# A change to a kernel

A Trainium2 kernel in Tile for eight cores. Each change is traced through the code before it is run; then its result is given, and at the end why.

## The inputs

From the reference program:

~~~python
kernel_name = 'mk_adaln_d1_jaxref_r8_40161d'
_drawn_inputs = setup_float32
def setup_float32(seed: int=0):
    np.random.seed(seed)
    _w = jnp.asarray
    def _L0_attn_setup():
        import jax, jax.numpy as jnp
        import numpy as np
        B, L, E, H = (4, 128, 128, 16)
        D = E // H
        SPARSITY = 0.4
        NEG_INF = jnp.float32(-1e+30)
        key = jax.random.key(0)
        ks = jax.random.split(key, 8)
        s = 0.02
        return {'hidden_states': jax.random.normal(ks[0], (B, L, E), jnp.float32), 'qkv_w': jax.random.normal(ks[1], (3 * E, E), jnp.float32) * s, 'qkv_b': jax.random.normal(ks[2], (3 * E,), jnp.float32) * s, 'r_w1': jax.random.normal(ks[3], (E // 4, E), jnp.float32) * s, 'r_b1': jax.random.normal(ks[4], (E // 4,), jnp.float32) * s, 'r_w2': jax.random.normal(ks[5], (H, E // 4), jnp.float32) * s, 'r_b2': jax.random.normal(ks[6], (H,), jnp.float32) * s}
    _L0_attn_in = _L0_attn_setup()
    def _L0_ffn_setup():
        import jax, jax.numpy as jnp
        import numpy as np
        B, T, D, E = (4, 128, 128, 8)
        HD = 4 * D
        key = jax.random.key(0)
        k1, k2, k3, k4 = jax.random.split(key, 4)
        std = 0.5 * D ** (-0.5)
        bound = 3.0 ** 0.5 * std
        x = jax.random.normal(k1, (B, T, D), dtype=jnp.float32)
        router_w = jax.random.normal(k2, (E, D), dtype=jnp.float32) * 0.02
        expert_fc = jax.random.uniform(k3, (E, D, HD), dtype=jnp.float32, minval=-bound, maxval=bound)
        expert_proj = jax.random.normal(k4, (E, D, HD), dtype=jnp.float32) * 0.02
        return {'x': x, 'router_w': router_w, 'expert_fc': expert_fc, 'expert_proj': expert_proj}
    _L0_ffn_in = _L0_ffn_setup()
    _L0_c = _w((lambda *s: np.random.randn(*s).astype(np.float32) * 0.05)(1, 128))
    _L0_wmod = _w((lambda *s: np.random.randn(*s).astype(np.float32) * 0.05)(128, 6 * 128) * 128 ** (-0.5))
    _d = {'L0_attn_hidden_states': _L0_attn_in['hidden_states'], 'L0_attn_qkv_w': _L0_attn_in['qkv_w'], 'L0_attn_qkv_b': _L0_attn_in['qkv_b'], 'L0_attn_r_w1': _L0_attn_in['r_w1'], 'L0_attn_r_b1': _L0_attn_in['r_b1'], 'L0_attn_r_w2': _L0_attn_in['r_w2'], 'L0_attn_r_b2': _L0_attn_in['r_b2'], 'L0_ffn_router_w': _L0_ffn_in['router_w'], 'L0_ffn_expert_fc': _L0_ffn_in['expert_fc'], 'L0_ffn_expert_proj': _L0_ffn_in['expert_proj'], 'L0_c': _L0_c, 'L0_wmod': _L0_wmod}
    _x0 = _d['L0_attn_hidden_states']
    _d['L0_attn_hidden_states'] = jax.random.normal(jax.random.fold_in(jax.random.key(0), 1), (1, 2048, 128), dtype=_x0.dtype)
    del _x0
    return _d
def setup_float32(seed=0):
    import zlib
    import numpy as np
    out = dict(_drawn_inputs(seed))
    spreads = {}
    factors = {'L0_attn_qkv_w': 8.0,
     'L0_attn_qkv_b': 8.0,
     'L0_attn_r_w1': 8.0,
     'L0_attn_r_b1': 8.0,
     'L0_attn_r_w2': 8.0}
    for name, (base, spread) in spreads.items():
        noise = np.random.default_rng([zlib.crc32(name.encode()), seed]).standard_normal(out[name].shape)
        drawn = base * np.exp(spread * noise) if base else spread * noise
        out[name] = jnp.asarray(drawn.astype(out[name].dtype))
    for name, factor in factors.items():
        out[name] = (out[name] * factor).astype(out[name].dtype)
    return out
def setup_inputs():
    return {k: jnp.asarray(v).astype(jnp.bfloat16) for k, v in setup_float32(0).items()}
~~~

## The kernel

This version passes the check below. Parts that the changes do not touch are left out, as marked.

~~~python
from concourse import bass, mybir
from concourse.kernels.custom_comms.mesh import (
    tile_mesh_allgather_device,
    tile_mesh_alltoall_device,
)
FP = mybir.dt.float32
BF = mybir.dt.bfloat16
I32 = mybir.dt.int32
U32 = mybir.dt.uint32
OP = mybir.AluOpType
AF = mybir.ActivationFunctionType
AX = mybir.AxisListType
GROUPS = [list(range(8))]
K_KEEP = 819
SL = 126
NCH = 13
LIM = 70.0
NBIG = 32
CEPS = 3.0 / (1 << 13)
UNIT = 33.0 / (1 << 22)
STEPS = [UNIT * 4096, UNIT * 64, UNIT]
N_DVE = [1344, 984, 860]
def input_shard_spec():
    c8 = ("core_a", "core_b", "hbm")
    return {"L0_attn_r_w2": (c8, None), "L0_attn_r_b2": (c8,)}
def kernel(tc, ins, outs):
    nc = tc.nc
    V, A, G, T, SP = nc.vector, nc.scalar, nc.gpsimd, nc.tensor, nc.sync
    x_d = ins["L0_attn_hidden_states"]
    out_d = outs[0]
    with tc.sbuf_pool(name="sb", bufs=1) as sb:
        def st(shape, dt, name):
            return sb.tile(shape, dt, name=name, tag=name)
        pidx = st([128, 1], FP, "pidx")
        G.iota(pidx[:], pattern=[[0, 1]], base=0, channel_multiplier=1, allow_small_or_imprecise_dtypes=True)
        col = st([128, 128], FP, "col")
        G.iota(col[:], pattern=[[1, 128]], base=0, channel_multiplier=0, allow_small_or_imprecise_dtypes=True)
        x_sb = st([128, 16, 128], BF, "x_sb")
        xv = x_d[0].rearrange("(p t) d -> p t d", t=16)
        ccol = st([128, 1], BF, "ccol")
        A.dma_start(out=ccol[:], in_=ins["L0_c"].rearrange("o d -> d o"))
        for i in range(4):
            (SP, A)[i % 2].dma_start(out=x_sb[:, 4 * i : 4 * i + 4, :], in_=xv[:, 4 * i : 4 * i + 4, :])
        wmod = st([128, 768], BF, "wmod")
        SP.dma_start(out=wmod[:], in_=ins["L0_wmod"][:, :])
        w1row = st([32, 128], BF, "w1row")
        SP.dma_start(out=w1row[:], in_=ins["L0_attn_r_w1"][:, :])
        w2T = st([64, 2], BF, "w2T")
        b1 = st([64, 1], BF, "b1")
        for i in range(2):
            SP.dma_start(out=w2T[32 * i : 32 * i + 32, :], in_=ins["L0_attn_r_w2"].rearrange("h k -> k h"))
            SP.dma_start(out=b1[32 * i : 32 * i + 32, :], in_=ins["L0_attn_r_b1"].rearrange("(r o) -> r o", o=1))
        b2 = st([128, 2], BF, "b2")
        SP.dma_start(out=b2[:], in_=ins["L0_attn_r_b2"].rearrange("(o h) -> o h", o=1).broadcast_to([128, 2]))
        pid = G.partition_id()
        wrow = st([48, 128], BF, "wrow")
        qkvw = ins["L0_attn_qkv_w"].rearrange("(b r) d -> b r d", b=3)
        brow = st([1, 48], BF, "brow")
        qkvb = ins["L0_attn_qkv_b"].rearrange("(o b r) -> o b r", o=1, b=3)
        for b in range(3):
            G.dma_start(out=wrow[16 * b : 16 * b + 16, :], in_=qkvw[b, bass.ds(pid * 16, 16), :])
        G.dma_start(out=brow[:].rearrange("o (b r) -> o b r", b=3), in_=qkvb[:, :, bass.ds(pid * 16, 16)])
        xmy = st([128, 2, 128], BF, "xmy")
        G.dma_start(out=xmy[:].unsqueeze(2), in_=x_d[0].rearrange("(p u r) d -> p u r d", u=2, r=8)[:, :, bass.ds(pid, 1), :])
        wga = st([128, 2, 9], BF, "wga")
        G.memset(wga[:], 0.0)
        G.dma_start(out=wga[:, :, 0:8], in_=ins["L0_wmod"][:, bass.ds(pid * 16 + 256, 16)].rearrange("p (h k) -> p h k", h=2))
        rwrow = st([8, 128], BF, "rwrow")
        SP.dma_start(out=rwrow[:], in_=ins["L0_ffn_router_w"][:, :])
        ms = tc.manual_schedule(engines={mybir.EngineType.PE, mybir.EngineType.Activation, mybir.EngineType.DVE, mybir.EngineType.Pool})
        ms.__enter__()
        ident = st([128, 128], BF, "ident")
        V.tensor_scalar(ident[:], col[:], pidx[:], None, op0=OP.is_equal)
        nident = st([128, 128], BF, "nident")
        le = st([128, 128], BF, "le")
        tri = st([128, 128], BF, "tri")
        V.tensor_scalar(tri[:], col[:], pidx[:], None, op0=OP.is_gt)
        V.tensor_scalar(le[:], col[:], pidx[:], None, op0=OP.is_le)
        V.tensor_scalar(nident[:], col[:], pidx[:], -1.0, op0=OP.is_equal, op1=OP.mult)
        mhalf = st([128, 1], FP, "mhalf")
        G.memset(mhalf[:], -0.5)
        wq_rep = st([128, 4, 32], BF, "wq_rep")
        G.memset(wq_rep[:], 0.0)
        bq_rep = st([1, 4, 32], BF, "bq_rep")
        G.memset(bq_rep[:], 0.0)
        onerow = st([1, 128], BF, "onerow")
        G.memset(onerow[:], 1.0)
        w2pad = st([64, 2, 2], BF, "w2pad")
        G.memset(w2pad[:], 0.0)
        madd = st([128, 4], FP, "madd")
        G.memset(madd[:], 0.0)
        G.memset(madd[:, 1:4:2], 1.0)
        zeros = st([128, 256], BF, "zeros")
        G.memset(zeros[:], 0.0)
        w2rep = st([64, 2, 2, 64], BF, "w2rep")
        scb = st([128, 2, 128], BF, "scb")
        b2h = st([128, 3], FP, "b2h")
        bkv_row = st([1, 2, 2, 8], BF, "bkv_row")
        flag = st([1, 1], I32, "flag")
        fc_sb = st([128, 8, 512], BF, "fc_sb")
        pjT = st([128, 4, 8, 128], BF, "pjT")
        offs = st([128, 3], FP, "offs")
        def constants_a():
            G.tensor_copy(bq_rep[:, :, 0:16], brow[:, 0:16].unsqueeze(1).broadcast_to([1, 4, 16]))
            G.tensor_copy(bkv_row[:], brow[:, 16:48].rearrange("p (v h d) -> p h v d", v=2, h=2))
            for i in range(2):
                G.tensor_copy(w2pad[32 * i : 32 * i + 32, i, :], w2T[32 * i : 32 * i + 32, :])
            G.tensor_copy(w2rep[:], w2pad[:].unsqueeze(3).broadcast_to([64, 2, 2, 64]))
            G.tensor_scalar(b2h[:, 0:2], b2[:], 0.5, None, op0=OP.mult)
            G.tensor_copy(b2h[0:64, 2:3], b2h[0:64, 0:1])
            G.tensor_copy(b2h[64:128, 2:3], b2h[64:128, 1:2])
            G.memset(pjT[0:1, 0, 0, 0:1], 0.0)
            G.memset(fc_sb[0:1, 0, 0:1], 0.0)
        ones = st([128, 128], BF, "ones")
# ... lines 115 to 134 left out
        def constants_b():
# ... lines 136 to 141 left out
            for q in range(3):
                G.memset(kc[:, q, :], 2.0 * K_KEEP - (2048.0 - N_DVE[q]))
            G.memset(kc[0:64, :, 1:2], 1.0e9)
            G.memset(kc[64:128, :, 0:1], 1.0e9)
# ... lines 146 to 172 left out
        s_key = st([128, 2048], FP, "s_key")
        s3 = st([128, 3, 2, 16], FP, "s3")
        mod = st([128, 4], FP, "mod")
        wall = st([128, 88], BF, "wall")
# ... lines 177 to 180 left out
        def kt_of(c, lo=0, hi=SL):
            i = max(q for q in range(4) if KT0[q] <= c)
            o = (c - KT0[i]) * SL
            return kTs[i][:, o + lo : o + hi]
# ... lines 185 to 187 left out
        with tc.psum_pool(name="psf", bufs=1) as pf:
            def ps(shape, dt, name, tag, bufs=1):
                return pf.tile(shape, dt, name=name, tag=tag, bufs=2 if tag in ("a", "t") else 1)
            pd = pxp.tile([128, 512], FP, name="pd", tag="p")
            def warm(n, src):
                for _ in range(n):
                    T.matmul(pd[:, 0 : src.shape[-1]], lhsT=ident[:], rhs=src, start=True, stop=True)
            th = st([128, 1], FP, "th")
            A.activation(th[:], ccol[:], AF.Tanh, scale=0.5)
# ... lines 197 to 200 left out
            def bn(t):
                V.bn_stats(stats[t // 8][:, t % 8, :], x_sb[:, t, :])
            def chain(g):
                s_, d_, v_, m_ = stats[g], dif[g], var[g], mean[g]
                V.tensor_tensor(d_[:], s_[:, :, 1], s_[:, :, 4], op=OP.subtract)
                V.tensor_tensor(m_[:], s_[:, :, 1], s_[:, :, 4], op=OP.add)
                yield
                V.tensor_tensor(v_[:], s_[:, :, 2], s_[:, :, 5], op=OP.add)
                V.tensor_tensor(d_[:], d_[:], d_[:], op=OP.mult)
                yield
                V.tensor_scalar(m_[:], m_[:], 0.5, None, op0=OP.mult)
                V.tensor_scalar(d_[:], d_[:], 0.25, 1e-5, op0=OP.mult, op1=OP.add)
                yield
# ... lines 214 to 219 left out
            def norm(t, eng):
                g, i = t // 8, t % 8
                o = xn[t // 4][:, t % 4, :]
                if eng is A:
                    A.activation(o, x_sb[:, t, :], AF.Identity, bias=nmr[g][:, i : i + 1], scale=rstd[g][:, i : i + 1])
                else:
                    eng.tensor_scalar(o, x_sb[:, t, :], mean[g][:, i : i + 1], rstd[g][:, i : i + 1], op0=OP.subtract, op1=OP.mult)
            pw1 = ps([128, 88], BF, "pw1", "a")
            pm = ps([128, 8], FP, "pm", "a")
            pzt = pxp.tile([128, 227], FP, name="pzt", tag="x")
# ... lines 230 to 243 left out
            next(ch)
            V.tensor_tensor(schl[:, 1:2], sc[:], schl[:, 0:1], op=OP.subtract)
            for n, k in enumerate((0, 1, 3, 4)):
                for u in range(2):
# ... lines 248 to 252 left out
            def tr(j):
                pts[j] = ps([128, 512], BF, "pt", "t")
                for i in range(4):
                    T.transpose(pts[j][:, 128 * i : 128 * i + 128], xn[j][:, i, :], ident[:])
            def ht(j):
                cs = slice(512 * j, 512 * j + 512)
                V.tensor_scalar(hT[:, cs], pts[j][:], mod[:, 1:2], mod[:, 0:1], op0=OP.mult, op1=OP.add)
            def hid(j):
                cs = slice(512 * j, 512 * j + 512)
                g, i = j // 2, j % 2
                if i == 0:
                    phs[g] = ps([64, 512], FP, "ph", "a")
                T.matmul(phs[g][32 * i : 32 * i + 32, :], lhsT=wall[:, 0:32], rhs=hT[:, cs], start=True, stop=True)
            def relu(g):
                A.activation(h1[:, g, :], phs[g][:], AF.Relu, bias=b1[:])
            def kq(j):
                for t in range(4 * j, 4 * j + 4):
                    T.matmul(pkv[:, t // 8, 48 * (t % 8) : 48 * (t % 8) + 48], lhsT=hT[:, 128 * t : 128 * t + 128], rhs=wkq[:], start=True, stop=True)
            def key(j):
                cs = slice(512 * j, 512 * j + 512)
                pz = pxp.tile([128, 512], FP, name="pz", tag="p") if j == 0 else ps([128, 512], FP, "pz", "a" if j == 1 else "t")
                T.matmul(pz[:], lhsT=w2rep[:, j % 2].rearrange("p a b -> p (a b)"), rhs=h1[:, j // 2, :], start=True, stop=True)
                A.activation(s_key[:, cs], pz[:], AF.Tanh, scale=0.5, bias=b2h[:, 2:3])
            def ktok(g):
                for k in range(4):
                    o = pzt[:, 16 * g : 16 * g + 16].rearrange("p (i k h) -> p i k h", i=2, k=4)[:, :, k, :]
                    T.matmul(o, lhsT=h1[:, g, 128 * k : 128 * k + 128], rhs=w2pad[:], start=True, stop=True)
            def biases():
                T.matmul(pzt[:, 32:33], lhsT=bq_rep[:].rearrange("p a b -> p (a b)"), rhs=onerow[:, 0:1], start=True, stop=True)
                T.matmul(pzt[:, 33:65], lhsT=onerow[:], rhs=bkv_row[:].rearrange("p a b c -> p (a b c)"), start=True, stop=True)
                T.matmul(pzt[:, 65:81], lhsT=onerow[:], rhs=brow[:, 0:16], start=True, stop=True)
                for u in range(2):
                    T.matmul(pzt[:, 81:99], lhsT=scb[:, u, :], rhs=wga[:].rearrange("p a b -> p (a b)"), start=u == 0, stop=u == 1)
                for u in range(2):
                    T.matmul(pzt[:, 99:227], lhsT=scb[:, u, :], rhs=wmod[:, 640:768], start=u == 0, stop=u == 1)
            def kvev(g):
                pv = pkv[:, g, 0:384].rearrange("p (t c) -> p t c", c=48)
                V.tensor_tensor(
                    kvr[:, :, 0:16, 8 * g : 8 * g + 8],
                    pv[:, :, 0:32].rearrange("p t (h c) -> p h c t", h=2),
                    bias[:, 1:33].rearrange("p (h c) -> p h c", h=2).unsqueeze(3).broadcast_to([128, 2, 16, 8]),
                    op=OP.add,
                )
            def qtev(g):
                pv = pkv[:, g, 0:384].rearrange("p (t c) -> p t c", c=48)
                V.tensor_tensor(qtk[:, 8 * g : 8 * g + 8, :], pv[:, :, 32:48], bias[:, 33:49].unsqueeze(1).broadcast_to([128, 8, 16]), op=OP.add)
            norm(0, V)
            norm(1, A)
            norm(2, V)
            norm(3, A)
            tr(0)
            warm(1, x_sb[:, 0:4, :].rearrange("p a b -> p (a b)"))
            T.transpose(pw1[:, 0:32], w1row[:], ident[0:32, 0:32])
            T.transpose(pw1[:, 32:80], wrow[:], ident[0:48, 0:48])
            T.transpose(pw1[:, 80:88], rwrow[:], ident[0:8, 0:8])
            constants_a()
            SP.dma_start(out=zq[:].rearrange("p (k t) a b -> p k (t a b)", k=8), in_=zeros[:].unsqueeze(1).broadcast_to([128, 8, 256]))
            SP.dma_start(out=kbuf[:].rearrange("p c a b -> p (c a b)").rearrange("p (k f) -> p k f", k=8), in_=zeros[0:SL, 0:208].unsqueeze(1).broadcast_to([SL, 8, 208]))
            SP.dma_start(out=fc_sb[:], in_=ins["L0_ffn_expert_fc"].rearrange("e d h -> d e h"))
            SP.dma_start_transpose(out=pjT[:].rearrange("p j e d -> p j (e d)"), in_=ins["L0_ffn_expert_proj"].rearrange("e d h -> (e d) h"))
            G.tensor_copy(scb[:], schl[:].unsqueeze(2).broadcast_to([128, 2, 128]))
            for t in range(13, 16):
                bn(t)
            ch = chain(1)
            next(ch)
            V.tensor_tensor(mod[:], pm[:, 0:4], madd[:], op=OP.add)
            next(ch)
            norm(4, A)
            next(ch)
            norm(5, A)
            A.copy(wall[:], pw1[:])
            next(ch)
            norm(7, A)
            norm(6, V)
            tr(1)
            warm(1, x_sb[:, 0:4, :].rearrange("p a b -> p (a b)"))
            next(ch)
            G.tensor_copy(wkq[:, 0:32].rearrange("p (h v d) -> p h v d", h=2, v=2), wall[:, 48:80].rearrange("p (v h d) -> p h v d", v=2, h=2))
            G.tensor_copy(wkq[:, 32:48], wall[:, 32:48])
            biases()
            ht(0)
            norm(9, A)
            norm(11, A)
            dmy = st([128, 1], FP, "dmy")
            A.activation(dmy[:], xn[2][:, 3, 0:1], AF.Tanh)
            hid(0)
            warm(1, x_sb[:, 0:4, :].rearrange("p a b -> p (a b)"))
            norm(8, V)
            norm(10, V)
            ht(1)
            tr(2)
            hid(1)
            warm(2, x_sb[:, 0:4, :].rearrange("p a b -> p (a b)"))
            norm(12, V)
            norm(13, V)
            norm(14, V)
            norm(15, V)
            ht(2)
            tr(3)
            relu(0)
            hid(2)
            key(0)
            ht(3)
            hid(3)
            V.tensor_copy(bias[:], pzt[:, 32:227])
            relu(1)
            key(1)
            kq(0)
            kq(1)
            kvev(0)
            qtev(0)
            key(2)
            key(3)
            kq(2)
            kq(3)
            ktok(0)
            ktok(1)
            constants_b()
            graw = bias[:, 49:195]
            gsg = st([128, 146], FP, "gsg")
            gng = st([128, 146], FP, "gng")
            G.tensor_scalar(gsg[:], graw, 0.0, 2.0, op0=OP.is_ge, op1=OP.mult)
            G.tensor_scalar(gsg[:], gsg[:], -1.0, None, op0=OP.add)
            G.tensor_tensor(gng[:], graw, gsg[:], op=OP.mult)
            G.tensor_copy(wq_rep[:, :, 0:16], wall[:, 32:48].unsqueeze(1).broadcast_to([128, 4, 16]))
            sq = [st([128, 16, 2, 8], BF, "sqq"), st([128, 2, 8, 16], BF, "sqk")]
            s4 = [st([128, 16, 2, 4], FP, "sq4"), st([128, 2, 4, 16], FP, "sk4")]
            s2 = [st([128, 16, 2, 2], FP, "sq2"), st([128, 2, 2, 16], FP, "sk2")]
            qn = st([128, 16, 2], FP, "qn")
            kn = st([128, 2, 16], FP, "kn")
            def squares(i):
                if i == 1:
                    G.tensor_tensor(sq[1][:], kvr[:, :, 0:8, :], kvr[:, :, 0:8, :], op=OP.mult)
                    G.tensor_tensor(s4[1][:], sq[1][:, :, 0:4, :], sq[1][:, :, 4:8, :], op=OP.add)
                    G.tensor_tensor(s2[1][:], s4[1][:, :, 0:2, :], s4[1][:, :, 2:4, :], op=OP.add)
                    G.tensor_tensor(kn[:], s2[1][:, :, 0, :], s2[1][:, :, 1, :], op=OP.add)
                    return
                for g in range(2):
                    ts = slice(8 * g, 8 * g + 8)
                    if g == 1:
                        G.tensor_scalar(gng[:], gng[:], 0.25, None, op0=OP.max)
                    G.tensor_tensor(sq[0][:, ts].rearrange("p t h d -> p t (h d)"), qtk[:, ts], qtk[:, ts], op=OP.mult)
                G.tensor_tensor(s4[0][:], sq[0][:, :, :, 0:4], sq[0][:, :, :, 4:8], op=OP.add)
                G.tensor_tensor(s2[0][:], s4[0][:, :, :, 0:2], s4[0][:, :, :, 2:4], op=OP.add)
                G.tensor_tensor(qn[:], s2[0][:, :, :, 0], s2[0][:, :, :, 1], op=OP.add)
            qm = st([128, 2], BF, "qm")
            qx = st([2, 1], FP, "qx")
            qd = st([2, 2], BF, "qd")
            qmax = st([128, 2], FP, "qmax")
            nbig = st([128, 2, 16], BF, "nbig")
            pqm = ps([2, 128], BF, "pqm", "t")
            pqb = ps([128, 2], FP, "pqb", "t")
            def queries_mm():
                pq = ps([128, 2, 512], FP, "pq", "kv")
                for k in range(2):
                    c0 = 1024 * len(pqs) + 512 * k
                    T.matmul(pq[:, k, :], lhsT=wq_rep[:].rearrange("p a b -> p (a b)"), rhs=hT[:, c0 : c0 + 512], start=True, stop=True)
                pqs.append(pq)
            def queries_ev(g):
                A.activation(qT[:, 1024 * g : 1024 * g + 1024], pqs[g][:].rearrange("p a b -> p (a b)"), AF.Identity, bias=bias[:, 0:1])
            pqs = []
            def warmx(n, w=512):
                for _ in range(n):
                    T.matmul(pd[:, 0:w], lhsT=ident[:], rhs=hT[:, 0:w], start=True, stop=True)
            accs = [ps([128, 1], FP, f"acc{q}", "a") for q in range(2)]
            pd = pxp.tile([128, 512], FP, name="pd", tag="p")
            accB = pxp.tile([128, 3, 2], FP, name="accB", tag="x")
            thr = offs[:, 0:1]
            for q in range(3):
                jv = st([128, N_DVE[q]], BF, f"jv{q}")
                ja = st([128, 2048 - N_DVE[q]], BF, f"ja{q}")
                cv = st([128, 1], FP, f"cv{q}")
                ca = st([128, 1], FP, f"ca{q}")
                kcq = kc[:, q, :]
                lo = 0
                if q == 0:
                    lo = 1024
                    cvh = st([128, 1], FP, "cvh")
                    kcq = st([128, 3], FP, "kcq")[:]
                    V.scalar_tensor_tensor(jv[:, 0:lo], s_key[:, 0:lo], thr, two[:].broadcast_to([128, lo]), op0=OP.is_ge, op1=OP.mult, accum_out=cvh[:])
                V.scalar_tensor_tensor(jv[:, lo:], s_key[:, lo : N_DVE[q]], thr, two[:].broadcast_to([128, N_DVE[q] - lo]), op0=OP.is_ge, op1=OP.mult, accum_out=cv[:])
                if q == 0:
                    V.tensor_scalar(kcq, kc[:, 0, :], cvh[:], None, op0=OP.subtract)
                    qtev(1)
                A.activation(ja[:], s_key[:, N_DVE[q] : 2048], AF.Sign, bias=thr, scale=-1.0, accum_out=ca[:])
                if q == 0:
                    warmx(6)
                    squares(0)
                    for h in range(2):
                        A.activation(s3[:, 1, h, :], pzt[:, h:32:2], AF.Tanh, scale=0.5, bias=b2h[:, h : h + 1])
                elif q == 2:
                    warmx(3)
                    T.matmul(pqb[:], lhsT=ones[0:2, :], rhs=qd[:], start=True, stop=True)
                    warmx(2)
                mk = st([128, 3], BF, f"mk{q}")
                V.tensor_scalar(mk[:], kcq, ca[:], cv[:], op0=OP.add, op1=OP.is_le)
                if q < 2:
                    T.matmul(accs[q][:], lhsT=blk[:, q, :], rhs=mk[:, 2:3], start=q == 0, stop=True)
                if q == 0:
                    T.matmul(accs[1][:], lhsT=blk[:, q, :], rhs=mk[:, 2:3], start=True, stop=False)
                    T.matmul(accB[:].rearrange("p k h -> p (k h)"), lhsT=onerow[:], rhs=locr[:, 0, :], start=True, stop=False)
                    for k in range(3):
                        T.matmul(accB[:].rearrange("p k h -> p (k h)"), lhsT=stepw[0:1, k, :], rhs=locr[:, k // 2, :], start=False, stop=False)
                T.matmul(accB[:], lhsT=stepw[:, q, :], rhs=mk[:, 0:2].unsqueeze(1).broadcast_to([128, 3, 2]), start=False, stop=q == 2)
                if q == 0:
                    kvev(1)
                    squares(1)
                    G.tensor_copy(s3[:, 2], s3[:, 1])
                elif q == 1:
                    V.tensor_reduce(qm[:], qn[:].rearrange("p t h -> p h t"), axis=AX.X, op=OP.max)
                    T.transpose(pqm[:], qm[:], ident[:])
                if q < 2:
                    nthr = st([128, 1], FP, f"thr{q}")
                    V.scalar_tensor_tensor(nthr[:], accs[q][:], UNIT, offs[:, q + 1 : q + 2], op0=OP.mult, op1=OP.add)
                    thr = nthr[:]
                if q == 1:
                    V.tensor_reduce(qx[:], pqm[:], axis=AX.X, op=OP.max)
                    G.tensor_scalar(qd[:], ident[0:2, 0:2], qx[:], None, op0=OP.mult)
                    G.tensor_tensor(gate[:], gsg[:], gng[:], op=OP.mult)
                    G.iota(iota_s[:], pattern=[[1, SL], [0, 4]], base=-62, channel_multiplier=0, allow_small_or_imprecise_dtypes=True)
                elif q == 2:
                    V.tensor_tensor(kn[:], kn[:], pqb[:].unsqueeze(2).broadcast_to([128, 2, 16]), op=OP.mult)
                    V.tensor_scalar(nbig[:], kn[:], 8.0 * LIM * LIM, -4.0, op0=OP.is_le, op1=OP.mult)
                    V.tensor_tensor(s3[:, 0], nbig[:], s3[:, 1], op=OP.add)
                if q == 0:
                    queries_mm()
                    warmx(2)
            warmx(1)
            queries_ev(0)
            V.tensor_tensor(raw[:, 1:4], s3[:], accB[:].unsqueeze(3).broadcast_to([128, 3, 2, 16]), op=OP.is_ge)
            inc = st([128, 6, 16], BF, "inc")
            V.tensor_tensor_scan(
                inc[:].rearrange("p a t -> p (a t)"),
                rmask[:].rearrange("p a t -> p (a t)"),
                raw[:, 1:4].rearrange("p k h t -> p (k h t)"),
                0.0, op0=OP.mult, op1=OP.add,
            )
            pp = ps([128, 6, 16], FP, "pp", "a")
            T.matmul(pp[:], lhsT=onerow[:], rhs=hrow[:], start=True, stop=False)
            warmx(1)
            T.matmul(pp[:], lhsT=tri[:], rhs=inc[:, :, 15:16].broadcast_to([128, 6, 16]), start=False, stop=False)
            T.matmul(pp[:], lhsT=ident[:], rhs=inc[:], start=False, stop=False)
            T.matmul(pp[:, 2:6, :], lhsT=le[:], rhs=inc[:, 0:4, 15:16].broadcast_to([128, 4, 16]), start=False, stop=False)
            T.matmul(pp[:, 2:6, :], lhsT=nident[:], rhs=inc[:, 0:4, :], start=False, stop=True)
            warmx(1)
            warmx(1, 256)
            m = st([128, 3, 2, 16], BF, "m")
            V.tensor_tensor(m[:], raw[:, 1:4], raw[:, 0:3], op=OP.subtract)
            tb = st([128, 2, 16], BF, "tb")
            G.tensor_scalar(tb[:], nbig[:], 0.25, 1.0, op0=OP.mult, op1=OP.add)
            G.tensor_tensor(tb[:], tb[:], m[:, 2], op=OP.mult)
            pf2 = ps([1, 34], FP, "pf2", "a")
            T.matmul(pf2[:, 0:32], lhsT=c64[:], rhs=tb[:].rearrange("p h t -> p (h t)"), start=True, stop=True)
            T.matmul(pf2[:, 32:34], lhsT=ones[:, 0:1], rhs=inc[:, 0:2, 15], start=True, stop=True)
            V.scalar_tensor_tensor(pos4[:, 0:3].rearrange("p k h t -> p (k h t)"), pp[:].rearrange("p a t -> p (a t)"), -(1.0 + 62.0 + 17 * SL), m[:].rearrange("p k h t -> p (k h t)"), op0=OP.add, op1=OP.mult)
            pos = st([128, 2, 16], FP, "pos")
            V.tensor_reduce(pos[:], pos4[:].rearrange("p k h t -> p h t k"), axis=AX.X, op=OP.add)
            fl = st([1, 1], FP, "fl")
            V.tensor_reduce(fl[:], pf2[:], axis=AX.X, op=OP.max)
            chb = st([128, 2, 16], BF, "chb")
            V.tensor_scalar(chb[:], pos[:], (1.0 + CEPS) / SL, -192.0 * CEPS, op0=OP.mult, op1=OP.add)
            V.tensor_scalar(flag[:], fl[:], float(NBIG) + 0.5, None, op0=OP.is_gt)
            slot = st([128, 2, 16], BF, "slot")
            V.scalar_tensor_tensor(slot[:], chb[:], -float(SL), pos[:], op0=OP.mult, op1=OP.add)
            onef = st([128, 1], FP, "onef")
            G.memset(onef[:], 1.0)
            slotf = st([128, 2, 16], FP, "slotf")
            G.tensor_copy(slotf[:], slot[:])
            warmx(2)
            queries_mm()
            warmx(2)
            oh = st([128, 2, 7, 16], BF, "oh")
            S = [st([128, 3 + h, SL, 4], BF, f"S{h}") for h in range(2)]
            SA = st([128, 2, 4, SL], BF, "SA")
            X = [st([128, 4, 119, 4], BF, f"X{h}") for h in range(2)]
            def onehot(h, g, n):
                V.tensor_tensor(
                    S[h][:, g : g + n],
                    iota_s[:].unsqueeze(1).broadcast_to([128, n, SL, 4]),
                    slot[:, h, 4 * g : 4 * g + 4 * n].rearrange("p (g r) -> p g r", r=4).unsqueeze(2).broadcast_to([128, n, SL, 4]),
                    op=OP.is_equal,
                )
            d2 = [st([128, 4, SL], BF, f"d2{i}") for i in range(2)]
            def onehot_a(i):
                for k in range(4):
                    A.activation(d2[i][:, k, :], iota_s[:, :, 0], AF.Square, bias=slotf[:, i, 12 - 4 * i + k : 13 - 4 * i + k], scale=-1.0)
                A.activation(SA[:, i], d2[i][:], AF.Relu, bias=onef[:], scale=-1.0)
            def onehot_x(h, g, eng):
                eng.tensor_tensor(
                    X[h][:, g].rearrange("p (c k) r -> p c k r", c=7),
                    kvr[:, h, :, 4 * g : 4 * g + 4].unsqueeze(1).broadcast_to([128, 7, 17, 4]),
                    oh[:, h, :, 4 * g : 4 * g + 4].unsqueeze(2).broadcast_to([128, 7, 17, 4]),
                    op=OP.mult,
                )
            def compact(h, g):
                last = (2, 3)[h]
                for t in range(4 * g, 4 * g + 4):
                    one = SA[:, h, t % 4, :] if (h, g) in ((0, 3), (1, 2)) else S[h][:, g, :, t % 4]
                    T.matmul(pxv[h][:].rearrange("p a b -> p (a b)"), lhsT=one, rhs=X[h][:, g, :, t % 4], start=t == 0, stop=t == 4 * last + 3)
            def fill_k(h, k0=0, n=7, rows=SL):
                cs = slice(6 * h + k0, 6 * h + k0 + n)
                px = pxv[h][0:rows, k0 : k0 + n]
                V.tensor_scalar(kbuf[0:rows, cs, :, 8 * h : 8 * h + 8], px[:, :, 0:8].unsqueeze(2).broadcast_to([rows, n, 4, 8]), 0.25 / 8.0**0.5, None, op0=OP.mult)
                V.tensor_scalar(kbuf[0:rows, cs, :, 16 + h], px[:, :, 16:17].broadcast_to([rows, n, 4]), -0.0625, None, op0=OP.mult)
            def fill_v(h, k0=0, n=7, rows=SL):
                cs = slice(6 * h + k0, 6 * h + k0 + n)
                V.tensor_tensor(
                    vbuf[0:rows, cs, 9 * h : 9 * h + 9], pxv[h][0:rows, k0 : k0 + n, 8:17],
                    gate[0:rows, 9 * h : 9 * h + 9].unsqueeze(1).broadcast_to([rows, n, 9]), op=OP.mult,
                )
            def kt(i):
                c0, n = KT0[i], KT0[i + 1] - KT0[i]
                pk = ps([128, 4, SL], FP, "pk", "a")
                for k in range(n):
                    T.matmul(pk[:, k, :], lhsT=kbuf[:, c0 + k].rearrange("p a b -> p (a b)"), rhs=ident[0:SL, 0:SL], start=True, stop=True)
                A.copy(kTs[i][:], pk[:, 0:n, :].rearrange("p a b -> p (a b)"))
            def kt_b(i):
                c0, n = KT0[i], KT0[i + 1] - KT0[i]
                pk = pxp.tile([128, 4, SL], FP, name="pkb", tag="x")
                for k in range(n):
                    T.matmul(pk[:, k, :], lhsT=kbuf[:, c0 + k].rearrange("p a b -> p (a b)"), rhs=ident[0:SL, 0:SL], start=True, stop=True)
                V.tensor_copy(kTs[i][:], pk[:, 0:n, :].rearrange("p a b -> p (a b)"))
            def true_max():
                with tc.If(rv > 0):
                    onehot(1, 3, 1)
                    onehot_x(1, 3, V)
                    px1 = pxv[1]
                    pxv[1] = pxp.tile([SL, 7, 17], FP, name="px1b", tag="x")
                    for g in (0, 1, 2, 3):
                        compact(1, g)
                    fill_k(0, 0, 6)
                    fill_k(0, 6, 1, 63)
                    fill_k(1)
                    pxv[1] = px1
                    for i in range(4):
                        kt_b(i)
                    for t in range(16):
                        part = sb.tile([128, 4], FP, name="part", tag="part", bufs=2)
                        for k, ps_ in enumerate(((kTs[0][:],), (kTs[1][:], kTs[2][:, 0:63]), (kTs[2][:, 63 : 4 * SL],), (kTs[3][:],))):
                            pmx = pxp.tile([128, 512], FP, name="pmx", tag="x")
                            o = 0
                            for p in ps_:
                                T.matmul(pmx[:, o : o + p.shape[-1]], lhsT=qT[:, 128 * t : 128 * t + 128], rhs=p, start=True, stop=True)
# ... lines 596 to 598 left out
            def shift_a(h, j, n=1, pm1=None):
                if pm1 is None:
                    pm1 = pxp.tile([128, 4 * n, NBIG], FP, name="pm1", tag="x")
# ... lines 602 to 604 left out
                mxt = sb.tile([128, 4 * n], FP, name="mxt", tag=f"mxt{n}", bufs=2)
                V.tensor_reduce(mxt[:], pm1[:], axis=AX.X, op=OP.max)
                ts = slice(4 * j, 4 * (j + n))
                def finish():
                    V.tensor_tensor(
                        zq[:, ts, :, 16 + h],
                        mxt[:].unsqueeze(2).broadcast_to([128, 4 * n, 4]),
                        mfb[:, ts, h : h + 1].broadcast_to([128, 4 * n, 4]),
                        op=OP.max,
                    )
                return finish
            def shift_b(h, j, n=1):
                pq2 = pxp.tile([128, 4 * n, 128], BF, name="pq2", tag="x")
                cs = slice(512 * j, 512 * (j + n))
                for i in range(4 * n):
                    T.transpose(pq2[:, i], zq[:, 4 * j + i].rearrange("p a b -> p (a b)"), ident[:])
                V.tensor_tensor(qT2[h][:, cs], pq2[:].rearrange("p a b -> p (a b)"), qT[:, cs], op=OP.add)
            pxv = [pxp.tile([SL, 7, 17], FP, name="px0", tag="p"), ps([SL, 7, 17], FP, "px1", "t")]
            kbig = st([128, NBIG], BF, "kbig")
            onehot(0, 0, 2)
            V.tensor_tensor(oh[:], cidx[:], chb[:].unsqueeze(2).broadcast_to([128, 2, 7, 16]), op=OP.is_equal)
            onehot_x(0, 3, G)
            onehot_x(0, 0, V)
# ... lines 628 to 645 left out
            pkb = pxp.tile([128, NBIG], FP, name="pkb", tag="x")
            T.matmul(pkb[:], lhsT=kbuf[:, 0].rearrange("p a b -> p (a b)"), rhs=ident[0:SL, 0:NBIG], start=True, stop=True)
            V.tensor_copy(kbig[:], pkb[:])
            wd2 = ps([128, 512], FP, "wd2", "a")
            T.matmul(wd2[:], lhsT=ident[:], rhs=hT[:, 0:512], start=True, stop=True)
            onehot(1, 3, 1)
            fa = shift_a(0, 0)
# ... lines 653 to 681 left out
        def residual(u):
            V.tensor_tensor(x2[u][:], rcv[u][:].rearrange("p r k -> p (r k)"), xmy[:, u, :], op=OP.add)
            V.bn_stats(st2[u][:], x2[u][:])
            V.bn_aggr(mv2[u][:], st2[u][:])
            if u == 0:
                G.tensor_scalar(rs2[u][:], mv2[u][:, 1:2], 1e-5, None, op0=OP.add)
                G.tensor_tensor(rs2[u][:], rs2[u][:], mhalf[:], op=OP.pow)
            else:
                A.activation(rs2[u][:], mv2[u][:, 1:2], AF.Sqrt, bias=epst[:])
                V.reciprocal(rs2[u][:], rs2[u][:])
        def scale2(u):
            V.tensor_scalar(xn2[u][:], x2[u][:], mv2[u][:, 0:1], rs2[u][:], op0=OP.subtract, op1=OP.mult)
        def norm2(u):
            ph2 = pxp.tile([128, 128], BF, name="ph2", tag="x")
            T.transpose(ph2[:], xn2[u][:], ident[:])
            V.tensor_scalar(h2T[u][:], ph2[:], mod[:, 3:4], mod[:, 2:3], op0=OP.mult, op1=OP.add)
        def route_a(u):
            plg = pxp.tile([128, 8], FP, name="plg", tag="x")
            T.matmul(plg[:], lhsT=h2T[u][:], rhs=wall[:, 80:88], start=True, stop=True)
            V.max(mx[u][:], plg[:])
            V.max_index(mi[u][:], mx[u][:], plg[:])
            V.tensor_copy(mif[u][:], mi[u][:, 0:1])
            G.tensor_copy(mff[u][:], mi[u][:, 0:1])
            G.tensor_scalar(mask[u][:], iota8[:], mff[u][:], None, op0=OP.is_equal)
        def route_b(u):
            idxb[u] = pxp.tile([128, 128], FP, name="idxb", tag="x")
            T.matmul(idxb[u][:], lhsT=mif[u][:].broadcast_to([128, 128]), rhs=ident[:], start=True, stop=True)
            for e in range(8):
                V.scalar_tensor_tensor(h2m[u][:, e, :], idxb[u][:], float(e), h2T[u][:], op0=OP.is_equal, op1=OP.mult)
        def fc(u, k, e0, e1, js=None):
            for e in range(e0, e1):
                for j in js or (2 * k, 2 * k + 1):
                    T.matmul(pfc[u, k][:, j % 2, :], lhsT=fc_sb[:, e, 128 * j : 128 * j + 128], rhs=h2m[u][:, e, :], start=e == 0 and j % 2 == 0, stop=e == 7 and j % 2 == 1)
        with tc.psum_pool(name="psa", bufs=1, reuse_waits="tile") as pa:
# ... lines 716 to 718 left out
            bw = st([128, 8], FP, "bw")
            G.tensor_scalar(wcf[:], wall[:, 80:88], mod[:, 3:4], None, op0=OP.mult)
            G.tensor_copy(wc[:, 0], wcf[:])
            G.tensor_tensor(wc[:, 1], wcf[:], wc[:, 0], op=OP.subtract)
            G.tensor_copy(sh[:, 0:1], mod[:, 2:3])
            G.tensor_tensor(sh[:, 1:2], mod[:, 2:3], sh[:, 0:1], op=OP.subtract)
            def shift_logits():
                pbw = pxp.tile([128, 8], FP, name="pbw", tag="x")
                for i in range(2):
                    T.matmul(pbw[:], lhsT=sh[:, i : i + 1].broadcast_to([128, 128]), rhs=wall[:, 80:88], start=i == 0, stop=i == 1)
                V.tensor_copy(bw[:], pbw[:])
            for j in range(4):
                for e in (0, 4):
                    o = pjT[:, j, e : e + 4, :]
                    G.tensor_tensor(o, o, gb.unsqueeze(1).broadcast_to([128, 4, 128]), op=OP.mult)
            def scores(g, mid=()):
                full = pa.tile([128, 3, 512], FP, name="pst", tag="s", bufs=2)
                if len(g) == 1:
                    pfc[0, 1] = full[:, 1, 0:256].rearrange("p (a b) -> p a b", a=2)
                pT = sb.tile([SL, 3, 512], BF, name="pT", tag="pT", bufs=4)
                n = len(g)
                k0 = 1 if g[0] == (0, 0) else 0
                for k, (j, c) in enumerate(g):
# ... lines 742 to 745 left out
                    if k < k0:
                        o = pxp.tile([SL, 512], FP, name="pst0", tag="p")[:]
# ... lines 748 to 753 left out
            def value(j, c, pT, k):
                js = slice(4 * j, 4 * j + 4)
                if c == 6:
                    T.matmul(po[:, js, :], lhsT=ident[:], rhs=oA[:, js, :], start=True, stop=False)
                for i in range(4):
                    T.matmul(po[:, 4 * j + i, :], lhsT=pT[:, k, 128 * i : 128 * i + 128], rhs=vbuf[:, c, :], start=c == 0 and i == 0, stop=c in (5, 12) and i == 3)
                if c == 5:
                    V.tensor_copy(oA[:, js, :], po[:, js, :])
                if c == 12:
                    pv = po[:, js, :].rearrange("p t (h k) -> p t h k", h=2)
                    rd = sb.tile([128, 4, 2], FP, name="rd", tag="rd", bufs=2)
                    V.reciprocal(rd[:], pv[:, :, :, 8])
                    r0 = 4 * (j % 2)
                    V.tensor_tensor(
                        snd[j // 2][:, r0 : r0 + 4].rearrange("p t (h k) -> p t h k", h=2), pv[:, :, :, 0:8],
                        rd[:].unsqueeze(3).broadcast_to([128, 4, 2, 8]), op=OP.mult,
                    )
                    if j % 2 == 1:
# ... lines 772 to 781 left out
            def start(gi):
                pT = scores(groups[gi], mids.get(gi, ()))
                todo.append([(j, c, pT, k) for k, (j, c) in enumerate(groups[gi])])
            left = []
            def values():
                left.extend(todo.pop(0))
                while left:
                    j, c, pT, k = left.pop(0)
                    value(j, c, pT, k)
                    if c in (5, 12) and todo:
                        break
# ... lines 793 to 796 left out
            po = pxp.tile([128, 16, 18], FP, name="po", tag="p")
# ... lines 798 to 823 left out
            full2 = pa.tile([128, 3, 512], FP, name="full2", tag="s", bufs=2)
# ... lines 825 to 835 left out
        with tc.psum_pool(name="pse", bufs=1, reuse_waits="tile") as pe:
            def ps2(shape, dt, name, tag, bufs):
                return pe.tile(shape, dt, name=name, tag=tag, bufs=bufs)
# ... lines 839 to 841 left out
            def square(u, k, eng):
                pv = pfc[u, k][:, :, :]
                if eng is A:
                    A.activation(rel[u][k][:], pv, AF.Relu)
                    A.activation(act[u][k][:], rel[u][k][:], AF.Square)
                else:
                    V.tensor_scalar(rel[u][k][:], pv, 0.0, None, op0=OP.max)
                    V.tensor_tensor(act[u][k][:], rel[u][k][:], rel[u][k][:], op=OP.mult)
            def proj(u, q, js=range(4)):
                if (u, q) not in py:
                    py[u, q] = ps2([128, 2, 128], FP, "py", "c", 4)
                for j in js:
                    T.matmul(py[u, q][:], lhsT=act[u][j // 2][:, j % 2, :], rhs=pjT[:, j, 2 * q : 2 * q + 2, :], start=j == 0, stop=j == 3)
            def pick(u, q, eng):
                if eng is V:
                    V.tensor_tensor(ysb[u][q][:], py[u, q][:], mask[u][:, 2 * q : 2 * q + 2].unsqueeze(2).broadcast_to([128, 2, 128]), op=OP.mult)
                else:
                    for i in range(2):
                        A.activation(ysb[u][q][:, i, :], py[u, q][:, i, :], AF.Copy, scale=mask[u][:, 2 * q + i : 2 * q + i + 1])
            pz = {}
            def rows(u, es):
                for e in es:
                    if e == 0:
                        pz[u] = pxp.tile([128, 128], FP, name="pz", tag="p")
                    T.matmul(pz[u][:], lhsT=ident[:], rhs=ysb[u][e // 2][:, e % 2, :], start=e == 0, stop=e == es[-1])
            def share(u):
                tile_mesh_allgather_device(tc, every[u][:], res[u][:], "R p f -> S p R f", replica_groups=GROUPS, stream=2 + u)
                SP.dma_start(out=outv[:, u, :], in_=every[u][:].rearrange("p r f -> p (r f)"))
# ... lines 870 to 876 left out
            V.bn_aggr(mv2[1][:], st2[1][:])
            V.tensor_scalar(yc[:], x2[1][:], mv2[1][:, 0:1], None, op0=OP.subtract)
            A.activation(rel[0][1][:], pfc[0, 1], AF.Relu)
            A.activation(sd2[:], mv2[1][:, 1:2], AF.Sqrt, bias=epst[:])
# ... lines 881 to 883 left out
            pyc = pxp.tile([128, 128], BF, name="pyc", tag="x")
            T.transpose(pyc[:], yc[:], ident[:])
            A.copy(ycT[:], pyc[:])
            A.activation(act[0][1][:], rel[0][1][:], AF.Square)
            proj(0, 1, (0, 1))
            proj(0, 2, (0, 1))
            plg = pxp.tile([128, 8], FP, name="plg", tag="x")
# ... lines 891 to 893 left out
            ph2 = pxp.tile([128, 128], BF, name="ph2b", tag="p")
            T.transpose(ph2[:], xn2[1][:], ident[:])
            proj(0, 3, (1,))
            V.scalar_tensor_tensor(lg[:], bw[:], sd2[:], plg[:], op0=OP.mult, op1=OP.add)
# ... lines 898 to 901 left out
            G.tensor_copy(mff[1][:], mi[1][:, 0:1])
            G.tensor_scalar(mask[1][:], iota8[:], mff[1][:], None, op0=OP.is_equal)
            proj(0, 0, (2, 3))
            pick(0, 0, A)
# ... lines 906 to 931 left out
            pl = [ps2([128, 128], FP, "pl0", "c", 4), pxp.tile([128, 128], FP, name="pl1", tag="x")]
# ... lines 933 to 945 left out
            share(1)
        ms.__exit__(None, None, None)
        psx.__exit__(None, None, None)
~~~

## The check

Each version is built for the chip and then run in the instruction-level simulator with its race detector on. The run must end, and the outputs must be finite and agree with the reference within bounds. A version can fail by a data race, a semaphore race, a deadlock, NaN or inf, wrong values, a read of memory that it has not written, or a refusal by the build. The simulator fills memory that was never written with NaN and refuses most reads of bytes that still belong to an earlier tile. Tile gives a tile its slot at its first write; tiles of one tag take their slots in the order in which the code first writes them, while other ready work may be reordered; a deadlock over slots is found when the kernel is built.

## Change 1, to the kernel above

~~~diff
--- before.py
+++ after.py
@@ -19,7 +19,7 @@
 CEPS = 3.0 / (1 << 13)
 UNIT = 33.0 / (1 << 22)
 STEPS = [UNIT * 4096, UNIT * 64, UNIT]
-N_DVE = [1344, 984, 860]
+N_DVE = [1344, 912, 808]
 def input_shard_spec():
     c8 = ("core_a", "core_b", "hbm")
     return {"L0_attn_r_w2": (c8, None), "L0_attn_r_b2": (c8,)}
@@ -385,7 +385,6 @@
                     G.tensor_tensor(sq[1][:], kvr[:, :, 0:8, :], kvr[:, :, 0:8, :], op=OP.mult)
                     G.tensor_tensor(s4[1][:], sq[1][:, :, 0:4, :], sq[1][:, :, 4:8, :], op=OP.add)
                     G.tensor_tensor(s2[1][:], s4[1][:, :, 0:2, :], s4[1][:, :, 2:4, :], op=OP.add)
-                    G.tensor_tensor(kn[:], s2[1][:, :, 0, :], s2[1][:, :, 1, :], op=OP.add)
                     return
                 for g in range(2):
                     ts = slice(8 * g, 8 * g + 8)
@@ -399,7 +398,8 @@
             qx = st([2, 1], FP, "qx")
             qd = st([2, 2], BF, "qd")
             qmax = st([128, 2], FP, "qmax")
-            nbig = st([128, 2, 16], BF, "nbig")
+            KS = float(1 << 90)
+            BIG = 8.0 * LIM * LIM * KS
             pqm = ps([2, 128], BF, "pqm", "t")
             pqb = ps([128, 2], FP, "pqb", "t")
             def queries_mm():
@@ -444,6 +444,7 @@
                     warmx(3)
                     T.matmul(pqb[:], lhsT=ones[0:2, :], rhs=qd[:], start=True, stop=True)
                     warmx(2)
+                    V.tensor_tensor(kn[:], kn[:], pqb[:].unsqueeze(2).broadcast_to([128, 2, 16]), op=OP.mult)
                 mk = st([128, 3], BF, f"mk{q}")
                 V.tensor_scalar(mk[:], kcq, ca[:], cv[:], op0=OP.add, op1=OP.is_le)
                 if q < 2:
@@ -457,7 +458,6 @@
                 if q == 0:
                     kvev(1)
                     squares(1)
-                    G.tensor_copy(s3[:, 2], s3[:, 1])
                 elif q == 1:
                     V.tensor_reduce(qm[:], qn[:].rearrange("p t h -> p h t"), axis=AX.X, op=OP.max)
                     T.transpose(pqm[:], qm[:], ident[:])
@@ -467,13 +467,13 @@
                     thr = nthr[:]
                 if q == 1:
                     V.tensor_reduce(qx[:], pqm[:], axis=AX.X, op=OP.max)
-                    G.tensor_scalar(qd[:], ident[0:2, 0:2], qx[:], None, op0=OP.mult)
+                    G.tensor_scalar(qd[:], ident[0:2, 0:2], qx[:], KS, op0=OP.mult, op1=OP.mult)
+                    G.tensor_tensor(kn[:], s2[1][:, :, 0, :], s2[1][:, :, 1, :], op=OP.add)
+                    G.tensor_copy(s3[:, 2], s3[:, 1])
                     G.tensor_tensor(gate[:], gsg[:], gng[:], op=OP.mult)
                     G.iota(iota_s[:], pattern=[[1, SL], [0, 4]], base=-62, channel_multiplier=0, allow_small_or_imprecise_dtypes=True)
                 elif q == 2:
-                    V.tensor_tensor(kn[:], kn[:], pqb[:].unsqueeze(2).broadcast_to([128, 2, 16]), op=OP.mult)
-                    V.tensor_scalar(nbig[:], kn[:], 8.0 * LIM * LIM, -4.0, op0=OP.is_le, op1=OP.mult)
-                    V.tensor_tensor(s3[:, 0], nbig[:], s3[:, 1], op=OP.add)
+                    V.scalar_tensor_tensor(s3[:, 0], kn[:], BIG, s3[:, 1], op0=OP.subtract, op1=OP.min)
                 if q == 0:
                     queries_mm()
                     warmx(2)
@@ -499,8 +499,7 @@
             m = st([128, 3, 2, 16], BF, "m")
             V.tensor_tensor(m[:], raw[:, 1:4], raw[:, 0:3], op=OP.subtract)
             tb = st([128, 2, 16], BF, "tb")
-            G.tensor_scalar(tb[:], nbig[:], 0.25, 1.0, op0=OP.mult, op1=OP.add)
-            G.tensor_tensor(tb[:], tb[:], m[:, 2], op=OP.mult)
+            G.scalar_tensor_tensor(tb[:], kn[:], BIG, m[:, 2], op0=OP.is_gt, op1=OP.mult)
             pf2 = ps([1, 34], FP, "pf2", "a")
             T.matmul(pf2[:, 0:32], lhsT=c64[:], rhs=tb[:].rearrange("p h t -> p (h t)"), start=True, stop=True)
             T.matmul(pf2[:, 32:34], lhsT=ones[:, 0:1], rhs=inc[:, 0:2, 15], start=True, stop=True)
~~~

### Trace

1. The diff by hunk:
 - `N_DVE` becomes `[1344, 912, 808]`; this sizes `jv{q}`, `ja{q}`, the slices of `s_key` and `kc`.
 - In `squares(1)` the Pool sum into `kn` goes.
 - `nbig` goes; `KS = 2**90` and `BIG = 39200 * 2**90` arrive as Python floats.
 - At q == 2 the VectorE product `kn * pqb` moves before `mk`.
 - At q == 0 the Pool copy `s3[:, 2] <- s3[:, 1]` goes.
 - At q == 1 `qd` gains `* KS`, then the `kn` sum and the `s3[:, 2]` copy follow.
 - At q == 2 three VectorE lines become one `scalar_tensor_tensor` into `s3[:, 0]`.
 - `tb` becomes one Pool `scalar_tensor_tensor` over `kn` and `m[:, 2]`.

2. The split: does the count still come out? `cv` is 2 × (number ≥ thr) over the first N columns. `ca` is the sum of sign(thr − s) over the other 2048 − N, which is that many minus 2 × (number above), ties apart. The test is `kcq + ca <= cv` with `kc = 1638 − (2048 − N)`.
 - q = 0: N = 1344, constant 934; unchanged, with halves 0:1024 and 1024:1344.
 - q = 1: N = 912, constant 1638 − 1136 = 502; the test reduces to 2 × count ≥ 1638.
 - q = 2: N = 808, constant 1638 − 1240 = 398; the same reduction.
 `G.memset(kc[:, q, :], 2.0 * K_KEEP - (2048.0 - N_DVE[q]))` takes the number from the list, so the two stay consistent. The dtype of `kc` is in a left-out line, but 502 and 398 are even and below 512, exact even in bf16.

3. Space: `jv` and `ja` together hold 2048 bf16 elements per q before and after. `nbig` frees 64 bytes and no tile is added.

4. Who writes `kn` before its first read? `G.tensor_tensor(kn[:], s2[1][:, :, 0, :], s2[1][:, :, 1, :], op=OP.add)` is traced at q == 1. Its source `s2[1]` is written by Pool in `squares(1)` at q == 0, and `s2` is a list defined above the loop. The VectorE product is traced at q == 2, in a later trip, so it depends on the finished sum. Tile supplies the semaphore for Pool to VectorE, and for Pool to Pool on `s2[1]` too.

5. Can the earlier product close a cycle? At q == 2 VectorE does its count into `cv`, then waits on `pqb` and `kn`, then makes `mk`.
 - `pqb` needs PE to pass `warmx(3)` and read `qd`.
 - `qd` is Pool's at q == 1 and needs `qx`, made by VectorE at q == 1.
 - Pool's next line needs only `s2[1]`; the copy after it needs `s3[:, 1]`, made by ScalarE at q == 0.
 - The PE instructions before `pqb` are traced earlier; the one needing q = 2's `mk` is the accB matmul, traced after it.
 Every wait points to an earlier line, so the fixed order has no loop. The cost is time only.

6. Does the `pqb` bank collide or get reused early? `pqb` has tag "t", after `pqm`. The read moves earlier, which shortens its hold, and the next tile of the tag, `px1`, is written after the loop. PE's `warmx(2)` after the `pqb` matmul writes `pd`, tag "p", another bank. The product takes one PSUM input and one SBUF input, within the rule of one PSUM tensor for VectorE.

7. Scaled numbers: does anything overflow or lose bits? `qd` is `ident * qx * KS`. Off-diagonal entries are 0 × qx × KS = 0. KS is about 1.24e27, a power of two, so the bf16 rounding of `qd` is the old one shifted by 90 exponents. The matmul with `ones[0:2, :]` adds one nonzero and one zero. With squared norms even in the thousands the product is near 1e6 × 1.24e27 = 1e33, and BIG is about 4.85e31, both well below 3.4e38. BIG itself is exact: 39200 = 1225 × 32.

8. Does the new `s3[:, 0]` make the same decisions? The old value was s3[:, 1] − 4 when kn·q ≤ 39200, otherwise s3[:, 1]. The new one is min(kn − BIG, s3[:, 1]).
 - Below: fp32 spacing just under BIG is about 2^81 (39200 lies between 2^15 and 2^16; 15 − 23 + 90 = 82, so no finer than 2^81). The difference is thus a huge negative number, and `is_ge` against `accB` gives 0, as tanh − 4 did.
 - Above: the difference is at least about 2^82, so min leaves the tanh.
 - Equal: the difference is 0, where the two forms can part. This needs an exact fp32 hit on 39200, not something random inputs give.
 The huge value stays finite, and the printed reader is only the comparison producing `raw`. Shapes are all [128, 2, 16], with fp32 throughout.

9. `tb`: old `nbig * 0.25 + 1` is 0 for ≤ and 1 for >. The new `kn > BIG` gives the same 0 or 1, then times `m[:, 2]`. The Pool read of `kn` follows the q == 2 product, and both inputs lie in SBUF, so the ban on Pool touching PSUM is kept. Is the fused form legal on Pool? The printed kernel has this instruction only on VectorE; on Pool it has `tensor_scalar` comparisons and `tensor_tensor` products. The Trainium skill does not say whether Pool takes the fused one. Nothing printed refuses it; it remains the open doubt.

10. The moved `s3[:, 2]` copy: its reader is `V.tensor_tensor(raw[:, 1:4], s3[:], ...)` after the loop, which depends on all three slices. The old readers of `nbig` in print (`s3[:, 0]`, `tb`) are both replaced. Lines 628 to 645 and others are left out and cannot be checked for another use of `nbig` or unscaled `kn`.

11. Weighing: decisions, counts, ordering and space all carry through. The riskiest new access is VectorE's earlier read of `kn` and `pqb` at q == 2, closed by the `kn` and `qd` lines of q == 1 standing ahead of it. The remaining risk is a build refusal of Pool's `scalar_tensor_tensor`. The forecast is that the version passes.

Verdict before the run: it passes the check (chance of passing: 84 in 100).

### Result

The version was refused by the build.

~~~text
ValueError: I-580: Engine Pool is invalid for TensorScalarPtr instruction. Must be DVE. A scalar_tensor_tensor runs only on the Vector engine (DVE), and the compiler refuses the program. Use nc.vector.scalar_tensor_tensor
~~~

## Trying a fix

Step 9 left this open, and step 11 named it as the remaining risk. I-580 refuses TensorScalarPtr on Pool: the new `tb` line is the only printed `G.scalar_tensor_tensor`. Pool must form `kn > BIG` and the product with `m[:, 2]` separately.

~~~diff
--- before.py
+++ after.py
@@ -500,5 +500,6 @@
             V.tensor_tensor(m[:], raw[:, 1:4], raw[:, 0:3], op=OP.subtract)
             tb = st([128, 2, 16], BF, "tb")
-            G.scalar_tensor_tensor(tb[:], kn[:], BIG, m[:, 2], op0=OP.is_gt, op1=OP.mult)
+            G.tensor_scalar(tb[:], kn[:], BIG, None, op0=OP.is_gt)
+            G.tensor_tensor(tb[:], tb[:], m[:, 2], op=OP.mult)
             pf2 = ps([1, 34], FP, "pf2", "a")
             T.matmul(pf2[:, 0:32], lhsT=c64[:], rhs=tb[:].rearrange("p h t -> p (h t)"), start=True, stop=True)
~~~

Both replacement forms already occur on Pool in the passing kernel, and the second line is the old product unchanged. `BIG` fits fp32, so `tb` is the same 0 or 1 times `m[:, 2]`; no tile is added, and the reads stay in SBUF. The refusal may have hidden a left-out reader of `nbig`, `kn` or the scaled `qd`, or a fault in the new minimum. These are modest risks beside a direct cure. Chance of passing: 87 in 100.

The patched version passed the check.

The run confirms that splitting the line lifts the refusal and that the rest passes the check; the patched version was not run on a chip. It cures the fault for the check and adds no order beyond `tb`'s own chain. It gives up the fusion of `tb`. "Pool must form" is too strong: the message names `nc.vector.scalar_tensor_tensor`, which would keep one instruction. That form was not tried.

## Why change 1 failed

The build accepts a `scalar_tensor_tensor` on the Vector engine only; this rule comes from the message. Shapes, dtypes and operand values play no part in it. Before the change the `tb` arithmetic ran on Pool as a `tensor_scalar` followed by a `tensor_tensor`, two forms that Pool accepts, and each printed `scalar_tensor_tensor` was issued through `V`.

On a chip. The build refuses this version, so no program exists and nothing reaches a chip.

The trace in hindsight. Step 9 met the deciding line, asked "Is the fused form legal on Pool?", noted that the printed kernel has the instruction "only on VectorE", and then let it through because "Nothing printed refuses it". That treated silence as permission. The printed code gave the hint: Pool gets separate `tensor_scalar` and `tensor_tensor` lines, the removed `tb` pair among them. Step 11 kept the doubt but ranked VectorE's earlier read of `kn` and `pqb` as the riskiest access.

Step 8 also slipped in its spacing. 39200 lies between 2^15 and 2^16, so `BIG` lies between 2^105 and 2^106, where the fp32 spacing is 2^82 on both sides of `BIG`. "about 2^81" was half of that. The decision it supports is unaffected.

To carry over. When a change issues a `scalar_tensor_tensor`, whether by fusing two instructions or by moving one to another engine, check that the engine accepts that instruction: the build allows it on the Vector engine only, whatever the operands.
